# A change to a kernel

A Trainium2 kernel in raw Bass. Each change is traced through the code before it is run; then its result is given, and at the end why.

## The inputs

The reference program's inputs, by name, type and shape:

~~~text
x: float32 [4, 256, 128]
ctx_1024: float32 [4, 256, 128]
L0_attn_Wq: float32 [128, 128]
L0_attn_Wk: float32 [128, 128]
L0_attn_Wv: float32 [128, 128]
L0_attn_Wo: float32 [128, 128]
L0_xattn_W_kv: float32 [128, 256]
L0_xattn_W_q: float32 [128, 128]
L0_xattn_W_proj: float32 [128, 128]
L0_xattn_b_proj: float32 [128]
L0_ffn_gate_w: float32 [128, 8]
L0_ffn_w1: float32 [8, 128, 512]
L0_ffn_b1: float32 [8, 512]
L0_ffn_w2: float32 [8, 512, 128]
L0_ffn_b2: float32 [8, 128]
~~~

## The kernel

This version passes the check below. Parts that the changes do not touch are left out, as marked.

~~~python
from contextlib import ExitStack
import concourse.bass as bass
from concourse import mybir
ALU = mybir.AluOpType
ACT = mybir.ActivationFunctionType
AX_X = mybir.AxisListType.X
F32 = mybir.dt.float32
BF16 = mybir.dt.bfloat16
U32 = mybir.dt.uint32
NB, S, D = 4, 256, 128
P = 128
NT = S // P
NH, HD = 16, 8
NG, GH = 4, 4
NE, TOPK, FF = 8, 2, 512
NC = FF // P
NPART = 3
BLOCK = NPART * HD
ROWS = NPART * BLOCK
NFILL = NPART * NPART
MAXROW = ROWS
VW = 32
VC = HD + 1
NPAIR = NG // 2
SCALE = float(HD) ** -0.5
EPS = 1e-5
NHID = 4
NA = 3
UP_EARLY = 8
WARM = 10
EARLY_WARM = 16
MASKED = -2.0 ** 100
LARGEST = 2.0 ** 126
FFN_STEPS = ((-11, "u0"), (-10, "u1"), (-9, "u2"), (-8, "u3"), (-4, "u4"), (-3, "u5"), (-2, "u6"), (-1, "u7"),
             (1, "g0 g1"), (2, "d0 g2 d1"), (3, "d2 g3"), (4, "g4 g5 d3 d4"), (5, "s0 g6 g7 d5"), (6, "u8 d6"),
             (8, "d7 u9 d8"), (9, "s1 u10 d9 u11 d10 d11 s2"),
             (10, "u12 u13 d12 u14 d13 u15 d14 d15 s3"))
LAG = 11
NJOB = 2 * NB
GRP_UNITS = (3, 4)
def plan():
    extra, row_of = {}, {}
    def put(half, *step):
        extra.setdefault(half, []).append(step)
    start = [("keep_warm", 0, 2), ("ln_stats", 0, 0), ("constants", 0, 0), ("ln_apply", 0, 0), ("ln_turn", 0, 0),
             ("ln_stats", 0, 1), ("constants", 0, 1), ("ln_apply", 0, 1), ("qk_self", 0, 0), ("ln_stats", 0, 2),
             ("ln_stats", 0, 3), ("ln_turn", 0, 1), ("qk_cast", 0, 0), ("qk_self", 0, 1), ("stack_put", 0, 0), ("ctx_turn", 1, 0),
             ("ctx_turn", 1, 1), ("keep_warm", 0, 0), ("stack_fill", 0, 0), ("stack_get", 0, 0), ("k_cross", 1, 0),
             ("v_cross", 1, 0), ("keep_warm", 0, 1), ("stack_put", 0, 1), ("stack_fill", 0, 1), ("stack_get", 0, 1),
             ("ln_apply", 0, 2)]
    put(0, "ln_turn", 0, 2)
    put(1, "ln_apply", 0, 3)
    put(1, "v_self", 0, 0)
    put(2, "qk_self", 0, 2)
    put(3, "rope", 0, 2)
    put(3, "ln_turn", 0, 3)
    put(4, "k_cross", 1, 1)
    put(5, "qk_self", 0, 3)
    put(6, "v_cross", 1, 1)
    put(7, "ctx_turn", 1, 2)
    put(7, "max_turn", 0, 0)
    put(7, "max_rows", 0, 0)
    put(8, "rope", 0, 3)
    put(9, "k_cross", 1, 2)
    put(9, "ctx_turn", 1, 3)
    put(10, "v_cross", 1, 2)
    put(12, "k_cross", 1, 3)
    put(13, "v_cross", 1, 3)
    put(6, "stack_write", 0, 2, 1)
    put(9, "stack_write", 0, 2, 0)
    put(9, "stack_read", 0, 2, 1)
    put(10, "stack_read", 0, 2, 0)
    put(13, "stack_write", 0, 3, 1)
    put(14, "stack_write", 0, 3, 0)
    put(16, "stack_read", 0, 3, 1)
    put(16, "stack_read", 0, 3, 0)
    for b in range(NB):
        put(16 + 3 * b, "k_split", 1, b)
# ... lines 79 to 101 left out
    last = 2 * NG * NJOB + LAG
# ... lines 103 to 111 left out
    order = list(start)
    for half in range(last + 24):
        units = []
        for kind, m in (("scores_max", half), ("scores_exp", half - LAG)):
# ... lines 116 to 135 left out
        for _ in range(uses.get(kind, 0)):
# ... lines 137 to 140 left out
        st = dict(kind=kind, s=s, b=b, g=g[0] if g else 0, u=g[1] if len(g) > 1 else 0, misc=misc, unit=0,
                  norm=norms.get(kind, 0))
# ... lines 143 to 150 left out
    return steps, a_unit, b_unit
def heads_of(g):
    k, j = divmod(g, 2)
    return [k * 2 * GH + 2 * i + j for i in range(GH)]
def unit_of(s, g, u):
    heads = heads_of(g)
    if s == 0 and u == 0:
        return heads, 0
    if s == 0:
        return heads[2 * (u - 1):2 * u], 1
    return heads[2 * (u % 2):2 * (u % 2) + 2], u // 2
def a_units_until(job):
    return sum(NG * GRP_UNITS[j // NB] for j in range(job + 1))
def b_units_until(group):
    return sum(GRP_UNITS[n // (NG * NB)] for n in range(group + 1))
def build(nc, x, ctx_in, w_self, w_cross, b_proj, rope, gate_w, w1_biases, w2, out):
    steps, a_total, b_total = plan()
    use = {(st["kind"], st["s"], st["b"]): st["misc"] for st in steps if st["misc"]}
    scratch = nc.dram_tensor("scratch", [2, NB, 2, NPART, P, S], BF16).ap()
    with ExitStack() as ctx:
        def sb(name, shape, dt=F32):
            return ctx.enter_context(nc.sbuf_tensor(name, shape, dt))
        def sem(name):
            return ctx.enter_context(nc.semaphore(name))
        def sems(name, n=NB):
            return [sem(f"{name}{i}") for i in range(n)]
        res = sb("res", [P, NB, NT, D])
        ctx_tok = sb("ctx_tok", [P, NB, NT, D])
        wQK = sb("wQK", [P, 4, D])
# ... lines 180 to 185 left out
        ident16 = sb("ident16", [P, P], BF16)
        mask16 = sb("mask16", [P, GH, P], BF16)
# ... lines 188 to 197 left out
        xnT = sb("xnT", [P, NB, S])
        ctxT = sb("ctxT", [P, NB, S])
        rot = sb("rot", [P, 2, 2, 2, S])
        kc = sb("kc", [P, NB, S])
        hid = sb("hid", [P, NHID, NC, S])
        parts = hid[:, 0:3].rearrange("p n c t -> p (n c t)").bitcast(BF16).rearrange(
            "p (b w i t) -> p b w i t", b=NB, w=2, i=NPART)
        parts_ctx = sb("parts_ctx", [P, NB, NPART, S], BF16)
        stackQ = sb("stackQ", [MAXROW + 2, NB, NH, S], BF16)
        stackK = sb("stackK", [MAXROW + 2, NB, NH, S], BF16)
        ones16 = sb("ones16", [P, S], BF16)
        V = sb("V", [P, 2, NB, NT, NH // 2, 3 * VC])
        def values_in(s, b):
            both = V[:, s, b].rearrange("p t m c -> p (t m) c")
            whole = both[:, :, 0:HD]
            return bass.AP(whole.tensor, whole.offset, [whole.ap[0], whole.ap[1], [2 * VC, 2], [1, HD]])
        negmax = sb("negmax", [P, NB, NH, NT])
        maxT = sb("maxT", [NT * NH, NB, 2, P], BF16)
        E = sb("E", [P, 3, GH, NT, S])
        oT = sb("oT", [P, 2, NPAIR, S])
        rden = sb("rden", [P, 2, NT * NH])
        oN = sb("oN", [P, 2, NT, D])
        oNT = sb("oNT", [P, 2, S])
        seqsum = sb("seqsum", [P, NB, 1])
        small = sb("small", [P, NB, 8, NE])
        top_i = sb("top_i", [P, NB, NE], U32)
        b2all = sb("b2all", [P, TOPK, D])
        NW = 6
        w1s = sb("w1s", [P, NW, FF + NC])
        w2s = sb("w2s", [P, NW, NC, D])
        psA = ctx.enter_context(nc.psum_tensor("psA", [P, NA, 512], F32))
        psB = ctx.enter_context(nc.psum_tensor("psB", [P, 2, 512], F32))
        psV = ctx.enter_context(nc.psum_tensor("psV", [P, 512], F32))
        psM = ctx.enter_context(nc.psum_tensor("psM", [P, 2, 512], F32))
        def own_q(b):
            return 32 if b == 0 else 16
        def own_k(b):
            return 16 * NFILL if b < 2 else 16 * NPART
        def up_bank(q):
            if q < UP_EARLY:
                return psA[:, q % 2]
            return (psA[:, 0], psA[:, 1], psB[:, 0], psB[:, 1])[(q - UP_EARLY) % 4]
        def qk_banks(b):
            return psA[:, 1:3] if b == 1 else psB
        def sum_bank(b):
            return psA[:, 2] if b % 2 == 0 else psV
        x_in, ctx_loaded = sems("x_in"), sem("ctx_loaded")
        wQK_in, wVO_in, wC_in, rope_in = sem("wQK_in"), sem("wVO_in"), sem("wC_in"), sem("rope_in")
        gate_in, bproj_in = sem("gate_in"), sem("bproj_in")
        ident_set, row_mask_set, consts, v_init, v_zeroed = sem("ident_set"), sem("row_mask_set"), sem("consts"), sem("v_init"), sem("v_zeroed")
        ones16_set, ones_in = sem("ones16_set"), sem("ones_in")
        misc_full, misc_taken = sems("misc_full", 2), sems("misc_taken", 2)
        var_ready, rstd_ready, xn_ready = sem("var_ready"), sem("rstd_ready"), sem("xn_ready")
        parts_k_self, parts_q_self = sems("parts_k_self"), sems("parts_q_self")
        scr_k_self, scr_q_self, scr_q_rest = sems("scr_k_self"), sems("scr_q_self"), sem("scr_q_rest")
        parts_k, parts_q, scr_k = sems("parts_k"), sems("parts_q"), sems("scr_k")
        rope_first, qk_full = sem("rope_first"), sem("qk_full")
        first_sum, first_rest = sem("first_sum"), sem("first_rest")
        q_in, k_in, maxrow_in = sems("q_in"), sems("k_in"), sems("maxrow_in")
        a_full, a_taken = sem("a_full"), sem("a_taken")
        b_full, b_taken = sem("b_full"), sem("b_taken")
        v_full, v_taken = sem("v_full"), sem("v_taken")
        probs_ready = sem("probs_ready")
        seqrep, bias_added = sem("seqrep"), sem("bias_added")
        chosen, weights_ready = sem("chosen"), sem("weights_ready")
# ... lines 263 to 267 left out
        dve_own, pool_own = sem("dve_own"), sem("pool_own")
        def thrice(s, b, i, n):
            src = scratch[s, b, 0, i:i + n]
            return bass.AP(src.tensor, src.offset, [[NH * S, n * HD], [0, NPART], [1, NH * S]])
        block = ctx.enter_context(nc.Block())
        @block.sync
        def _(sp):
            for b in range(NB):
                sp.dma_start(res[:, b], x[b].rearrange("(t p) d -> p t d", p=P)).then_inc(x_in[b], 16)
                if b == 0:
                    sp.dma_start(wQK[:, :, :], w_self[:, 0:4, :]).then_inc(wQK_in, 16)
                    sp.dma_start(rope_sb[:, :, :], rope).then_inc(rope_in, 16)
            sp.dma_start(ctx_tok[:, :, :, :],
                         ctx_in.rearrange("b (t p) d -> p (b t) d", p=P)).then_inc(ctx_loaded, 16)
# ... lines 282 to 285 left out
            def write_parts(s, b, which, src, done):
                sp.dma_start(scratch[s, b, which].rearrange("i p t -> p i t"), src).then_inc(done, 16)
            def read_q(s, b):
                sp.dma_start(stackQ[0:ROWS, b], thrice(s, b, 0, NPART)).then_inc(q_in[b], 16)
            def fill_k(b, i, r, ready):
                sp.wait_ge(ready, r + 1)
                sp.dma_start(stackK[i * BLOCK + r:(i + 1) * BLOCK:NPART, b], parts[:, b, 1, r]).then_inc(k_in[b], 16)
            def fill_q(b, i, r, ready):
                sp.wait_ge(ready, i + 1)
                sp.dma_start(stackQ[i * BLOCK + r:(i + 1) * BLOCK:NPART, b], parts[:, b, 0, i]).then_inc(q_in[b], 16)
            def read_k(s, b):
                src = scratch[s, b, 1]
                by_part = bass.AP(src.tensor, src.offset, [[NH * S, HD], [P * S, NPART], [1, NH * S]])
                for i in range(NPART):
                    r = i * NPART * HD
                    sp.dma_start(stackK[r:r + NPART * HD, b], by_part).then_inc(k_in[b], 16)
            sp.wait_ge(ones16_set, 1)
            for i in range(2):
# ... lines 304 to 306 left out
            for st in steps:
# ... lines 308 to 310 left out
                        for i in range(NPART):
                            fill_k(b, i, r, parts_k_self[b])
                if kind == "stack_fill" and s == 1:
                    for i in range(NPART):
                        for r in range(NPART):
                            fill_q(b, i, r, parts_q[b])
                if kind == "stack_get" and b == 1:
                    sp.wait_ge(scr_q_self[b], 16)
                    read_q(s, b)
                if kind == "stack_write":
                    which = st["g"]
                    sp.wait_ge((parts_q_self[b], parts_k_self[b])[which], NPART)
                    write_parts(s, b, which, parts[:, b, which], (scr_q_self[b], scr_k_self[b])[which])
                if kind == "stack_read":
                    which = st["g"]
                    sp.wait_ge((scr_q_self[b], scr_k_self[b])[which], 16)
                    if which == 1:
                        read_k(s, b)
                    else:
                        read_q(s, b)
                if kind == "stack_write_k":
                    sp.wait_ge(parts_k[b], NPART)
                    write_parts(s, b, 1, parts_ctx[:, b], scr_k[b])
                if kind == "stack_read_k":
                    sp.wait_ge(b_full, b_units_until(NG * (b + 1) - 1))
                    sp.wait_ge(scr_k[b], 16)
                    read_k(s, b)
# ... lines 338 to 366 left out
        def _(pool):
            own = [0]
            def then(ins):
                own[0] += 1
                ins.then_inc(pool_own, 1)
                pool.wait_ge(pool_own, own[0])
            def split(src, dst, ready):
                pool.tensor_copy(dst[:, 0], src).then_inc(ready, 1)
                pool.wait_ge(ready, 1)
                then(pool.tensor_tensor(src, src, dst[:, 0], ALU.subtract))
                pool.tensor_copy(dst[:, 1], src).then_inc(ready, 1)
                pool.wait_ge(ready, 2)
                pool.tensor_tensor(dst[:, 2], src, dst[:, 1], ALU.subtract).then_inc(ready, 1)
            def causal(m, sign):
                pool.affine_select(out=m[:, :, :], in_=m[:, :, :], compare_op=ALU.is_ge, fill=MASKED, base=0,
                                   pattern=[[0, GH], [-sign, P]], channel_multiplier=sign).then_inc(consts, 1)
            then(pool.memset(neg_half[:, :], -0.5))
            then(pool.memset(ident[:, :], 0.0))
# ... lines 385 to 387 left out
            v_pairs = V[:, :, :, :, :, :].rearrange("p w b t m c -> p (w b t m) c")
            pool.memset(v_pairs[:, :, HD:VC], 1.0).then_inc(v_init, 1)
            pool.memset(v_pairs[:, :, 3 * VC - 1:3 * VC], 1.0).then_inc(v_init, 1)
            pool.memset(ones[:, :], 1.0).then_inc(consts, 1)
            pool.memset(euler[:, :], 2.718281828459045).then_inc(consts, 1)
            pool.memset(ident16[:, :], 0.0)
            then(pool.memset(row_mask[:, :], 0.0))
            then(pool.memset(mask16[:, :, :], 0.0))
            def rsqrt_var(n, b):
                pool.wait_ge(var_ready, n + 1)
                then(pool.tensor_scalar(rstd[:, b, :], mv[:, b, :, 1], EPS, None, ALU.add))
                pool.tensor_tensor(rstd[:, b, :], rstd[:, b, :], neg_half[:, :], ALU.pow).then_inc(rstd_ready, 1)
                pool.wait_ge(rstd_ready, n + 1)
            for st in steps:
                kind, s, b, g, misc = st["kind"], st["s"], st["b"], st["g"], st["misc"]
                if kind == "ln_stats":
                    rsqrt_var(st["norm"], b)
                if kind == "constants" and b == 0:
                    pool.affine_select(out=ident16[:, :], in_=ident16[:, :], compare_op=ALU.not_equal, fill=1.0, base=0,
                                       pattern=[[-1, P]], channel_multiplier=1).then_inc(consts, 1)
                    causal(mask16, 1)
                    pool.wait_ge(consts, 4)
                    pool.tensor_copy(row_mask[:, P:S], mask16[:, 0, :]).then_inc(row_mask_set, 1)
                if kind == "constants" and b == 1:
                    pool.memset(v_pairs[:, :, VC:2 * VC], 0.0).then_inc(v_init, 1)
                    then(pool.memset(mask16T[:, :, :], 0.0))
                    causal(mask16T, -1)
                if kind == "rope":
                    pool.wait_ge(rope_first, b + 1)
                    for w, ready in ((1, parts_k_self[b]), (0, parts_q_self[b])):
                        cs, sn = rot[:, b % 2, 0, w], rot[:, b % 2, 1, w]
                        then(pool.tensor_tensor(cs, cs, sn, ALU.add))
                        split(cs, parts[:, b, w], ready)
                if kind == "q_cross":
                    bank, k = misc[0]
                    pool.wait_ge(misc_taken[bank], k)
                    split(rot[:, b % 2, 0, 0], parts[:, b, 0], parts_q[b])
# ... lines 425 to 427 left out
                    pool.tensor_tensor(res[:, b], res[:, b],
                                       bproj[:, :].rearrange("p (o d) -> p o d", o=1).to_broadcast([P, NT, D]),
                                       ALU.add).then_inc(bias_added, 1)
                if kind == "k_split":
                    for bank, k in use[("k_cross", s, b)]:
# ... lines 433 to 439 left out
                if kind == "moe_up" and s == 0 and g == 0:
# ... lines 441 to 445 left out
                    both = b2all[:, 0:1, :].to_broadcast([P, NT, D])
                    pool.tensor_tensor(res[:, b], res[:, b], both, ALU.add).then_inc(bias2_added, 1)
        @block.vector
        def _(dve):
            own = [0]
            def then(ins):
                own[0] += 1
                ins.then_inc(dve_own, 1)
                dve.wait_ge(dve_own, own[0])
            def split(src, dst, ready):
                dve.tensor_copy(dst[:, 0], src).then_inc(ready, 1)
                dve.wait_ge(ready, 1)
                then(dve.tensor_tensor(src, src, dst[:, 0], ALU.subtract))
                dve.tensor_copy(dst[:, 1], src).then_inc(ready, 1)
                dve.wait_ge(ready, 2)
                dve.tensor_tensor(dst[:, 2], src, dst[:, 1], ALU.subtract).then_inc(ready, 1)
            def rope_terms(banks, out, sem_done):
                as_is, turned = (banks[:, n].rearrange("p (w t) -> p w t", w=2) for n in range(2))
                dve.tensor_tensor(out[:, 0], as_is, rope_sb[:, 0:1, :].to_broadcast([P, 2, S]), ALU.mult)
                dve.tensor_tensor(out[:, 1], turned, rope_sb[:, 1:2, :].to_broadcast([P, 2, S]),
                                  ALU.mult).then_inc(sem_done, 1)
            dve.memset(psV[:, :], 0.0).then_inc(v_zeroed, 1)
            for st in steps:
                kind, s, b, g, misc, unit = st["kind"], st["s"], st["b"], st["g"], st["misc"], st["unit"]
                job = s * NB + b
                if kind == "ln_stats":
                    if s == 0:
                        dve.wait_ge(x_in[b], 16)
                    for t in range(NT):
# ... lines 475 to 480 left out
                if kind == "ln_apply":
                    dve.wait_ge(rstd_ready, st["norm"] + 1)
                    for t in range(NT):
                        last = dve.tensor_scalar(xn[:, b, t, :], res[:, b, t, :], mv[:, b, t, 0:1], rstd[:, b, t:t + 1],
                                                 ALU.subtract, ALU.mult)
                    last.then_inc(xn_ready, 1)
                if kind == "rope" or (kind == "qk_self" and b < 2):
                    if b == 0:
                        dve.wait_ge(rope_in, 16)
                    dve.wait_ge(qk_full, b + 1)
                    if b >= 2:
                        dve.wait_ge(parts_q_self[b - 2], NPART)
                    rope_terms(qk_banks(b), rot[:, b % 2], rope_first)
                    if b < 2:
                        dve.wait_ge(rope_first, b + 1)
                        if b == 0:
                            both = ((1, parts_k_self[b]), (0, parts_q_self[b]))
                            for w, ready in both:
                                dve.tensor_tensor(rot[:, b, 0, w], rot[:, b, 0, w], rot[:, b, 1, w],
                                                  ALU.add).then_inc(first_sum, 1)
                            for n, (w, ready) in enumerate(both):
                                dve.wait_ge(first_sum, n + 1)
                                dve.wait_ge(ready, 1)
                                dve.tensor_tensor(rot[:, b, 0, w], rot[:, b, 0, w], parts[:, b, w, 0],
                                                  ALU.subtract).then_inc(first_rest, 1)
                            for n, (w, ready) in enumerate(both):
                                dve.wait_ge(first_rest, n + 1)
                                dve.wait_ge(ready, 2)
                                dve.tensor_tensor(parts[:, b, w, 2], rot[:, b, 0, w], parts[:, b, w, 1],
                                                  ALU.subtract).then_inc(ready, 1)
                            continue
                        for w, ready in ((1, parts_k_self[b]), (0, parts_q_self[b])):
                            cs = rot[:, b, 0, w]
                            then(dve.tensor_tensor(cs, cs, rot[:, b, 1, w], ALU.add))
                            split(cs, parts[:, b, w], ready)
                if kind == "scores_max":
                    u, bank = st["u"], unit % NA
                    dve.wait_ge(a_full, unit + 1)
                    heads, t = unit_of(s, g, u)
                    nh = len(heads)
                    scores = psA[:, bank].rearrange("p (h k) -> p h k", h=nh)
                    if s == 0:
# ... lines 523 to 525 left out
                        if unit >= 2:
                            dve.wait_ge(a_taken, unit - 1)
                        for i, h in enumerate(heads):
                            last = dve.tensor_tensor_reduce(out=masked[:, unit % 2, i * keys:(i + 1) * keys], in0=scores[:, i, 0:keys],
# ... lines 530 to 533 left out
                        continue
                    dve.tensor_reduce(negmax[:, b, heads[0]:heads[-1] + 1:2, t], scores, AX_X, ALU.max, negate=True).then_inc(a_taken, 1)
                if kind == "max_rows":
                    bank, k = use[("max_turn", s, b)][0]
# ... lines 538 to 554 left out
                if kind == "o_proj":
# ... lines 556 to 559 left out
                    y = psM[:, bank, 0:S].rearrange("p (t d) -> p t d", t=NT)
                    dve.tensor_tensor(res[:, b], res[:, b], y, ALU.add).then_inc(misc_taken[bank], 1)
                    dve.wait_ge(misc_taken[bank], k)
                if kind == "route_mean":
# ... lines 564 to 586 left out
                if kind == "moe_up" and 2 * (b * TOPK + s) + g < UP_EARLY:
                    n = b * TOPK + s
                    q = 2 * n + g
                    if q == 0:
                        for i in range(NB):
                            dve.wait_ge(q_in[i], own_q(i) + 16 * NFILL)
                    dve.wait_ge(up_full, q + 1)
                    dve.tensor_copy(hid[:, n % NHID, 2 * g:2 * g + 2, :],
                                    up_bank(q).rearrange("p (c t) -> p c t", c=2)).then_inc(up_taken, 1)
                if kind == "moe_out":
                    dve.wait_ge(down_done, 2 * TOPK * (b + 1))
                    dve.wait_ge(bias2_added, b + 1)
                    dve.tensor_tensor(res[:, b], res[:, b], sum_bank(b)[:, 0:S].rearrange("p (t d) -> p t d", t=NT),
                                      ALU.add).then_inc(y_taken, 1)
        @block.scalar
        def _(act):
            for st in steps:
                kind, s, b, g, misc, unit = st["kind"], st["s"], st["b"], st["g"], st["misc"], st["unit"]
                job = s * NB + b
                if kind == "ln_turn":
                    bank, k = misc[0]
                    act.wait_ge(misc_full[bank], k)
                    if s < 2:
                        act.activation(xnT[:, b, :], psM[:, bank, 0:S], ACT.Copy).then_inc(misc_taken[bank], 1)
                    else:
                        act.activation(xnT[:, b, :], psM[:, bank, 0:S], ACT.Copy,
                                       accum_out=seqsum[:, b, 0:1]).then_inc(misc_taken[bank], 1)
                if kind == "qk_cast":
                    for n, done in enumerate((first_sum, first_rest)):
                        for m, (w, ready) in enumerate(((1, parts_k_self[b]), (0, parts_q_self[b]))):
                            act.wait_ge(done, m + 1)
                            act.activation(parts[:, b, w, n], rot[:, b, 0, w], ACT.Copy).then_inc(ready, 1)
                if kind == "stack_put" and b == 0:
                    act.wait_ge(parts_q_self[b], 2)
                    act.dma_start(scratch[0, b, 0, 0:2].rearrange("i p t -> p i t"),
                                  parts[:, b, 0, 0:2]).then_inc(scr_q_self[b], 16)
                    act.wait_ge(parts_q_self[b], NPART)
                    act.dma_start(scratch[0, b, 0, 2], parts[:, b, 0, 2]).then_inc(scr_q_rest, 16)
                if kind == "stack_put" and b == 1:
                    act.wait_ge(parts_q_self[b], NPART)
                    act.dma_start(scratch[0, b, 0].rearrange("i p t -> p i t"),
                                  parts[:, b, 0]).then_inc(scr_q_self[b], 16)
                if kind == "stack_get" and b == 0:
                    act.wait_ge(scr_q_self[b], 16)
                    act.dma_start(stackQ[0:2 * BLOCK, b], thrice(0, b, 0, 2)).then_inc(q_in[b], 16)
                    act.wait_ge(scr_q_rest, 16)
                    act.dma_start(stackQ[2 * BLOCK:ROWS, b], thrice(0, b, 2, 1)).then_inc(q_in[b], 16)
                if kind == "ctx_turn":
                    bank, k = misc[0]
                    act.wait_ge(misc_full[bank], k)
                    act.activation(ctxT[:, b, :], psM[:, bank, 0:S], ACT.Copy).then_inc(misc_taken[bank], 1)
                if kind in ("v_self", "v_cross"):
                    bank, k = misc[0]
                    act.wait_ge(misc_full[bank], k)
                    act.activation(values_in(s, b),
                                   psM[:, bank, 0:S].rearrange("p (m j d) -> p m j d", j=2, d=HD),
                                   ACT.Copy).then_inc(misc_taken[bank], 1)
                if kind == "k_cross":
                    bank, k = misc[0]
                    act.wait_ge(misc_full[bank], k)
                    act.activation(kc[:, b], psM[:, bank, 0:S], ACT.Copy).then_inc(misc_taken[bank], 1)
                if kind == "q_cross":
                    bank, k = misc[0]
                    act.wait_ge(misc_full[bank], k)
                    act.wait_ge(parts_q_self[2 + b] if b < 2 else parts_q[b - 2], NPART)
                    act.activation(rot[:, b % 2, 0, 0], psM[:, bank, 0:S], ACT.Copy).then_inc(misc_taken[bank], 1)
                if kind == "scores_exp":
                    grp = job * NG + g
                    u, bank = st["u"], unit % 2
                    if grp >= 3 and u == 0:
                        act.wait_ge(v_full, grp - 2)
                    act.wait_ge(b_full, unit + 1)
                    if s == 0 and u < 2:
                        dst = E[:, grp % 3, 2 * u:2 * u + 2, 0, :]
# ... lines 661 to 666 left out
                if kind == "values" and g % 2 == 1:
                    grp = job * NG + g
                    act.wait_ge(v_full, grp + 1)
                    if g == 1 and job >= 2:
                        for bank, k in use[("o_turn", *divmod(job - 2, NB))]:
                            act.wait_ge(misc_full[bank], k)
                    act.activation(oT[:, job % 2, g // 2, :], psV[:, 0:S], ACT.Copy).then_inc(v_taken, 1)
                if kind == "o_back":
                    bank, k = misc[0]
                    act.wait_ge(misc_full[bank], k)
                    act.activation(oNT[:, job % 2, :], psM[:, bank, 0:S], ACT.Copy).then_inc(misc_taken[bank], 1)
                if kind in ("moe_up", "moe_gelu"):
                    n = b * TOPK + s
# ... lines 680 to 694 left out
        def _(pe):
            def misc_free(bank, k):
                if k > 1:
                    pe.wait_ge(misc_taken[bank], k - 1)
            def taken(kind, s, b):
                for bank, k in use[(kind, s, b)]:
                    pe.wait_ge(misc_taken[bank], k)
            def turn(src, bank):
                for t in range(NT):
                    last = pe.transpose(psM[:, bank, t * P:(t + 1) * P], src[:, t, :], ident[:, :])
                return last
            for st in steps:
# ... lines 707 to 711 left out
                if kind == "ln_turn":
                    if s == 0 and b == 0:
                        pe.wait_ge(ident_set, 1)
                    pe.wait_ge(xn_ready, st["norm"] + 1)
                    turn(xn[:, b], bank).then_inc(misc_full[bank], 1)
                if kind == "qk_self":
                    if b == 0:
                        pe.wait_ge(wQK_in, 16)
                    taken("ln_turn", 0, b)
                    if b >= 2:
                        pe.wait_ge(rope_first, 2 * b - 3)
                    for w in range(4):
                        last = pe.matmul(qk_banks(b)[:, w // 2, w % 2 * S:(w % 2 + 1) * S], wQK[:, w, :], xnT[:, b, :],
                                         start=True, stop=True)
                    last.then_inc(qk_full, 1)
                if kind == "v_self":
                    if b == 0:
                        pe.wait_ge(wVO_in, 16)
                    for t in range(NT):
# ... lines 731 to 737 left out
                if kind == "k_cross":
# ... lines 739 to 741 left out
                    pe.matmul(psM[:, bank, 0:S], wC[:, 1, :], ctxT[:, b, :], start=True,
                              stop=True).then_inc(misc_full[bank], 1)
                if kind == "v_cross":
                    for t in range(NT):
                        last = pe.matmul(psM[:, bank, t * P:(t + 1) * P], ctxT[:, b, t * P:(t + 1) * P], wC[:, 2, :],
                                         start=True, stop=True)
                    last.then_inc(misc_full[bank], 1)
                if kind == "q_cross":
                    taken("ln_turn", 1, b)
                    pe.matmul(psM[:, bank, 0:S], wC[:, 0, :], xnT[:, b, :], start=True,
                              stop=True).then_inc(misc_full[bank], 1)
                if kind == "keep_warm" and b == 2:
                    pe.wait_ge(ones16_set, 1)
                    for _ in range(EARLY_WARM):
                        pe.matmul(psA[:, 0, 0:S], ones16[:, 0:P], ones16[:, :], start=True, stop=True)
                if kind == "keep_warm" and b < 2:
                    pe.wait_ge(consts, 4)
                    for _ in range(WARM):
                        pe.matmul(psA[:, 0], ident16[:, :], mask16[:, :, :].rearrange("p h k -> p (h k)"), start=True,
                                  stop=True)
                if kind == "scores_max":
                    u, bank = st["u"], unit % NA
                    if g == 0 and u == 0:
                        pe.wait_ge(q_in[b], own_q(b) + 16 * NFILL * s)
                        pe.wait_ge(k_in[b], own_k(b) + 16 * NPART * s)
                    if unit >= NA:
                        pe.wait_ge(a_taken, unit - NA + 1)
                    elif unit > 0:
                        pe.wait_ge(rope_first, 2)
                    heads, t = unit_of(s, g, u)
                    keys = (t + 1) * P if s == 0 else S
                    for i, h in enumerate(heads):
                        last = pe.matmul(psA[:, bank, i * keys:(i + 1) * keys], stackQ[0:ROWS, b, h, t * P:(t + 1) * P],
                                         stackK[0:ROWS, b, h, 0:keys], start=True, stop=True)
                    last.then_inc(a_full, 1)
                if kind == "max_turn":
                    pe.wait_ge(a_taken, a_units_until(job))
                    pe.transpose(psM[0:NT * NH, bank, 0:P], negmax[:, b], ident[:, :]).then_inc(misc_full[bank], 1)
                if kind == "scores_exp":
                    u, bank = st["u"], unit % 2
                    if g == 0 and u == 0:
                        pe.wait_ge(maxrow_in[b], 32 * (s + 1))
                    if unit >= 2:
                        pe.wait_ge(b_taken, unit - 1)
                    if s == 0:
                        heads, t, q0 = (heads_of(g)[2 * u:2 * u + 2], 0, 0) if u < 2 else (heads_of(g), 1, P)
# ... lines 788 to 791 left out
                    if unit == 0:
                        pe.wait_ge(ones_in, 32)
                        pe.wait_ge(consts, 5)
                    if unit < 2:
                        pe.wait_ge(rope_first, NB)
                    for i, h in enumerate(heads):
                        last = pe.matmul(psB[:, bank, i * n:(i + 1) * n], stackK[:, b, h, t * P:(t + 1) * P],
# ... lines 799 to 824 left out
                if kind == "o_turn":
                    pe.wait_ge(v_taken, NPAIR * (job + 1))
                    for t in range(NT):
                        for i in range(NPAIR):
# ... lines 829 to 831 left out
                if kind == "o_back":
                    taken("o_turn", s, b)
                    turn(oN[:, job % 2], bank).then_inc(misc_full[bank], 1)
                if kind == "o_proj":
                    taken("o_back", s, b)
# ... lines 837 to 841 left out
                if kind == "route":
# ... lines 843 to 845 left out
                    pe.matmul(psM[:, bank, 0:NE], xn[:, b, 0, :], gate_sb[:, :], start=True,
                              stop=True).then_inc(misc_full[bank], 1)
                if kind == "moe_up":
                    n = b * TOPK + s
# ... lines 850 to 884 left out
def kernel(x, ctx_1024, L0_attn_Wq, L0_attn_Wk, L0_attn_Wv, L0_attn_Wo, L0_xattn_W_kv, L0_xattn_W_q,
# ... lines 886 to 901 left out
    rope = np.stack([np.repeat(np.cos(angle), NH, axis=0), np.repeat(np.sin(angle) * sign, NH, axis=0)], axis=1)
# ... lines 903 to 912 left out
    args = [nc.dram_tensor(k, v.shape, mybir.dt.from_np(v.dtype), kind="ExternalInput").ap() for k, v in arrays.items()]
    out = nc.dram_tensor("out_dram", (NB, S, D), F32, kind="ExternalOutput").ap()
# ... lines 915 to 918 left out
~~~

## The check

Each version is built for the chip and then run in the instruction-level simulator with its race detector on. The run must end, and the outputs must be finite and agree with the reference within bounds. A version can fail by a data race, a semaphore race, a deadlock, NaN or inf, wrong values, a read of memory that it has not written, or a refusal by the build. The simulator fills memory that was never written with NaN and refuses most reads of bytes that still belong to an earlier tile. The race detector takes semaphore waits and drains, with what follows from them, as order. Queue order serves between TensorE's matmuls and transposes, except in the row-tile case below; on another engine it does not order a compute instruction's write after an earlier compute instruction's read, whatever the distance. It also counts as data races, when nothing orders them, two engines on one PSUM bank and 32-partition quadrant, reads included; two matmuls from different row tiles of one tiling mode into one bank and quadrant; and two Pool instructions in which different Q7 cores both read or both write the same 16 partitions, the cores being counted from each operand's start partition. A wait on an engine's compute instruction covers its earlier compute instructions. Most reads of SBUF or PSUM bytes last written under another tensor's name are refused, padding included.

## Change 1, to the kernel above

~~~diff
--- before.py
+++ after.py
@@ -27,8 +27,7 @@
 NHID = 4
 NA = 3
 UP_EARLY = 8
-WARM = 10
-EARLY_WARM = 16
+WARM = 16
 MASKED = -2.0 ** 100
 LARGEST = 2.0 ** 126
 FFN_STEPS = ((-11, "u0"), (-10, "u1"), (-9, "u2"), (-8, "u3"), (-4, "u4"), (-3, "u5"), (-2, "u6"), (-1, "u7"),
@@ -42,33 +41,37 @@
     extra, row_of = {}, {}
     def put(half, *step):
         extra.setdefault(half, []).append(step)
-    start = [("keep_warm", 0, 2), ("ln_stats", 0, 0), ("constants", 0, 0), ("ln_apply", 0, 0), ("ln_turn", 0, 0),
-             ("ln_stats", 0, 1), ("constants", 0, 1), ("ln_apply", 0, 1), ("qk_self", 0, 0), ("ln_stats", 0, 2),
-             ("ln_stats", 0, 3), ("ln_turn", 0, 1), ("qk_cast", 0, 0), ("qk_self", 0, 1), ("stack_put", 0, 0), ("ctx_turn", 1, 0),
-             ("ctx_turn", 1, 1), ("keep_warm", 0, 0), ("stack_fill", 0, 0), ("stack_get", 0, 0), ("k_cross", 1, 0),
-             ("v_cross", 1, 0), ("keep_warm", 0, 1), ("stack_put", 0, 1), ("stack_fill", 0, 1), ("stack_get", 0, 1),
-             ("ln_apply", 0, 2)]
-    put(0, "ln_turn", 0, 2)
-    put(1, "ln_apply", 0, 3)
+    start = [("keep_warm", 0, 0), ("ln_stats", 0, 0), ("constants", 0, 0), ("ln_apply", 0, 0), ("ln_turn", 0, 0),
+             ("ln_stats", 0, 1), ("constants", 0, 1), ("ln_apply", 0, 1), ("qk_self", 0, 0), ("ln_turn", 0, 1),
+             ("qk_cast", 0, 0), ("ln_stats", 0, 2), ("qk_self", 0, 1), ("stack_fill", 0, 0)]
+    start += [("q_select", 0, 0, g, u) for g in range(NG) for u in range(2)]
+    start += [("ln_apply", 0, 2), ("ln_stats", 0, 3), ("ln_turn", 0, 2), ("stack_put", 0, 1), ("stack_fill", 0, 1)]
+    put(0, "qk_self", 0, 2)
+    put(1, "rope", 0, 2)
     put(1, "v_self", 0, 0)
-    put(2, "qk_self", 0, 2)
-    put(3, "rope", 0, 2)
+    put(2, "stack_get", 0, 1)
+    put(2, "ln_apply", 0, 3)
+    put(2, "ctx_turn", 1, 0)
     put(3, "ln_turn", 0, 3)
-    put(4, "k_cross", 1, 1)
-    put(5, "qk_self", 0, 3)
+    put(3, "ctx_turn", 1, 1)
+    put(4, "qk_self", 0, 3)
+    put(5, "k_cross", 1, 0)
+    put(5, "v_cross", 1, 0)
+    put(6, "k_cross", 1, 1)
     put(6, "v_cross", 1, 1)
-    put(7, "ctx_turn", 1, 2)
     put(7, "max_turn", 0, 0)
+    put(5, "stack_write", 0, 2, 1)
+    put(7, "stack_write", 0, 2, 0)
     put(7, "max_rows", 0, 0)
+    put(8, "stack_read", 0, 2, 1)
+    put(8, "stack_read", 0, 2, 0)
     put(8, "rope", 0, 3)
+    put(8, "ctx_turn", 1, 2)
     put(9, "k_cross", 1, 2)
     put(9, "ctx_turn", 1, 3)
     put(10, "v_cross", 1, 2)
     put(12, "k_cross", 1, 3)
     put(13, "v_cross", 1, 3)
-    put(6, "stack_write", 0, 2, 1)
-    put(9, "stack_write", 0, 2, 0)
-    put(9, "stack_read", 0, 2, 1)
     put(10, "stack_read", 0, 2, 0)
     put(13, "stack_write", 0, 3, 1)
     put(14, "stack_write", 0, 3, 0)
@@ -214,6 +217,8 @@
         negmax = sb("negmax", [P, NB, NH, NT])
         maxT = sb("maxT", [NT * NH, NB, 2, P], BF16)
         E = sb("E", [P, 3, GH, NT, S])
+        one_hot = E[:, 2].rearrange("p h t s -> p (h t s)").bitcast(BF16)[:, 0:NH * 5 * BLOCK].rearrange(
+            "p (h c) -> p h c", h=NH)
         oT = sb("oT", [P, 2, NPAIR, S])
         rden = sb("rden", [P, 2, NT * NH])
         oN = sb("oN", [P, 2, NT, D])
@@ -230,15 +235,13 @@
         psV = ctx.enter_context(nc.psum_tensor("psV", [P, 512], F32))
         psM = ctx.enter_context(nc.psum_tensor("psM", [P, 2, 512], F32))
         def own_q(b):
-            return 32 if b == 0 else 16
+            return 0 if b == 0 else 16
         def own_k(b):
             return 16 * NFILL if b < 2 else 16 * NPART
         def up_bank(q):
             if q < UP_EARLY:
                 return psA[:, q % 2]
             return (psA[:, 0], psA[:, 1], psB[:, 0], psB[:, 1])[(q - UP_EARLY) % 4]
-        def qk_banks(b):
-            return psA[:, 1:3] if b == 1 else psB
         def sum_bank(b):
             return psA[:, 2] if b % 2 == 0 else psV
         x_in, ctx_loaded = sems("x_in"), sem("ctx_loaded")
@@ -249,10 +252,12 @@
         misc_full, misc_taken = sems("misc_full", 2), sems("misc_taken", 2)
         var_ready, rstd_ready, xn_ready = sem("var_ready"), sem("rstd_ready"), sem("xn_ready")
         parts_k_self, parts_q_self = sems("parts_k_self"), sems("parts_q_self")
-        scr_k_self, scr_q_self, scr_q_rest = sems("scr_k_self"), sems("scr_q_self"), sem("scr_q_rest")
+        scr_k_self, scr_q_self = sems("scr_k_self"), sems("scr_q_self")
         parts_k, parts_q, scr_k = sems("parts_k"), sems("parts_q"), sems("scr_k")
         rope_first, qk_full = sem("rope_first"), sem("qk_full")
         first_sum, first_rest = sem("first_sum"), sem("first_rest")
+        one_hot_zeroed, one_hot_set = sem("one_hot_zeroed"), sem("one_hot_set")
+        q_selected, q_copied = sem("q_selected"), sem("q_copied")
         q_in, k_in, maxrow_in = sems("q_in"), sems("k_in"), sems("maxrow_in")
         a_full, a_taken = sem("a_full"), sem("a_taken")
         b_full, b_taken = sem("b_full"), sem("b_taken")
@@ -314,9 +319,6 @@
                     for i in range(NPART):
                         for r in range(NPART):
                             fill_q(b, i, r, parts_q[b])
-                if kind == "stack_get" and b == 1:
-                    sp.wait_ge(scr_q_self[b], 16)
-                    read_q(s, b)
                 if kind == "stack_write":
                     which = st["g"]
                     sp.wait_ge((parts_q_self[b], parts_k_self[b])[which], NPART)
@@ -405,6 +407,11 @@
                 if kind == "constants" and b == 0:
                     pool.affine_select(out=ident16[:, :], in_=ident16[:, :], compare_op=ALU.not_equal, fill=1.0, base=0,
                                        pattern=[[-1, P]], channel_multiplier=1).then_inc(consts, 1)
+                    pool.wait_ge(one_hot_zeroed, 1)
+                    pool.wait_ge(consts, 3)
+                    middle = one_hot[:, :, 2 * BLOCK:3 * BLOCK].rearrange("p h (d r) -> p h d r", r=NPART)
+                    by_head = ident16[:, :].rearrange("p (d h o) -> p h d o", h=NH, o=1)
+                    pool.tensor_copy(middle, by_head.to_broadcast([P, NH, HD, NPART])).then_inc(one_hot_set, 1)
                     causal(mask16, 1)
                     pool.wait_ge(consts, 4)
                     pool.tensor_copy(row_mask[:, P:S], mask16[:, 0, :]).then_inc(row_mask_set, 1)
@@ -412,9 +419,11 @@
                     pool.memset(v_pairs[:, :, VC:2 * VC], 0.0).then_inc(v_init, 1)
                     then(pool.memset(mask16T[:, :, :], 0.0))
                     causal(mask16T, -1)
-                if kind == "rope":
+                if kind == "rope" or (kind == "qk_self" and b == 1):
                     pool.wait_ge(rope_first, b + 1)
                     for w, ready in ((1, parts_k_self[b]), (0, parts_q_self[b])):
+                        if b == 1 and w == 1:
+                            continue
                         cs, sn = rot[:, b % 2, 0, w], rot[:, b % 2, 1, w]
                         then(pool.tensor_tensor(cs, cs, sn, ALU.add))
                         split(cs, parts[:, b, w], ready)
@@ -465,6 +474,7 @@
                 dve.tensor_tensor(out[:, 1], turned, rope_sb[:, 1:2, :].to_broadcast([P, 2, S]),
                                   ALU.mult).then_inc(sem_done, 1)
             dve.memset(psV[:, :], 0.0).then_inc(v_zeroed, 1)
+            dve.memset(one_hot[:, :, :], 0.0).then_inc(one_hot_zeroed, 1)
             for st in steps:
                 kind, s, b, g, misc, unit = st["kind"], st["s"], st["b"], st["g"], st["misc"], st["unit"]
                 job = s * NB + b
@@ -490,7 +500,7 @@
                     dve.wait_ge(qk_full, b + 1)
                     if b >= 2:
                         dve.wait_ge(parts_q_self[b - 2], NPART)
-                    rope_terms(qk_banks(b), rot[:, b % 2], rope_first)
+                    rope_terms(psB, rot[:, b % 2], rope_first)
                     if b < 2:
                         dve.wait_ge(rope_first, b + 1)
                         if b == 0:
@@ -509,10 +519,9 @@
                                 dve.tensor_tensor(parts[:, b, w, 2], rot[:, b, 0, w], parts[:, b, w, 1],
                                                   ALU.subtract).then_inc(ready, 1)
                             continue
-                        for w, ready in ((1, parts_k_self[b]), (0, parts_q_self[b])):
-                            cs = rot[:, b, 0, w]
-                            then(dve.tensor_tensor(cs, cs, rot[:, b, 1, w], ALU.add))
-                            split(cs, parts[:, b, w], ready)
+                        cs = rot[:, b, 0, 1]
+                        then(dve.tensor_tensor(cs, cs, rot[:, b, 1, 1], ALU.add))
+                        split(cs, parts[:, b, 1], parts_k_self[b])
                 if kind == "scores_max":
                     u, bank = st["u"], unit % NA
                     dve.wait_ge(a_full, unit + 1)
@@ -616,21 +625,19 @@
                         for m, (w, ready) in enumerate(((1, parts_k_self[b]), (0, parts_q_self[b]))):
                             act.wait_ge(done, m + 1)
                             act.activation(parts[:, b, w, n], rot[:, b, 0, w], ACT.Copy).then_inc(ready, 1)
-                if kind == "stack_put" and b == 0:
-                    act.wait_ge(parts_q_self[b], 2)
-                    act.dma_start(scratch[0, b, 0, 0:2].rearrange("i p t -> p i t"),
-                                  parts[:, b, 0, 0:2]).then_inc(scr_q_self[b], 16)
-                    act.wait_ge(parts_q_self[b], NPART)
-                    act.dma_start(scratch[0, b, 0, 2], parts[:, b, 0, 2]).then_inc(scr_q_rest, 16)
-                if kind == "stack_put" and b == 1:
+                if kind == "q_select":
+                    pair = 2 * g + st["u"]
+                    h = heads_of(g)[2 * st["u"]]
+                    act.wait_ge(q_selected, pair + 1)
+                    act.activation(stackQ[0:ROWS, b, h:h + 3:2, :],
+                                   psA[0:ROWS, pair % NA].rearrange("p (h t) -> p h t", h=2), ACT.Copy).then_inc(q_copied, 1)
+                if kind == "stack_put":
                     act.wait_ge(parts_q_self[b], NPART)
                     act.dma_start(scratch[0, b, 0].rearrange("i p t -> p i t"),
                                   parts[:, b, 0]).then_inc(scr_q_self[b], 16)
-                if kind == "stack_get" and b == 0:
+                if kind == "stack_get":
                     act.wait_ge(scr_q_self[b], 16)
-                    act.dma_start(stackQ[0:2 * BLOCK, b], thrice(0, b, 0, 2)).then_inc(q_in[b], 16)
-                    act.wait_ge(scr_q_rest, 16)
-                    act.dma_start(stackQ[2 * BLOCK:ROWS, b], thrice(0, b, 2, 1)).then_inc(q_in[b], 16)
+                    act.dma_start(stackQ[0:ROWS, b], thrice(s, b, 0, NPART)).then_inc(q_in[b], 16)
                 if kind == "ctx_turn":
                     bank, k = misc[0]
                     act.wait_ge(misc_full[bank], k)
@@ -718,10 +725,10 @@
                     if b == 0:
                         pe.wait_ge(wQK_in, 16)
                     taken("ln_turn", 0, b)
-                    if b >= 2:
-                        pe.wait_ge(rope_first, 2 * b - 3)
+                    if b > 0:
+                        pe.wait_ge(rope_first, b)
                     for w in range(4):
-                        last = pe.matmul(qk_banks(b)[:, w // 2, w % 2 * S:(w % 2 + 1) * S], wQK[:, w, :], xnT[:, b, :],
+                        last = pe.matmul(psB[:, w // 2, w % 2 * S:(w % 2 + 1) * S], wQK[:, w, :], xnT[:, b, :],
                                          start=True, stop=True)
                     last.then_inc(qk_full, 1)
                 if kind == "v_self":
@@ -750,24 +757,35 @@
                     taken("ln_turn", 1, b)
                     pe.matmul(psM[:, bank, 0:S], wC[:, 0, :], xnT[:, b, :], start=True,
                               stop=True).then_inc(misc_full[bank], 1)
-                if kind == "keep_warm" and b == 2:
+                if kind == "keep_warm":
                     pe.wait_ge(ones16_set, 1)
-                    for _ in range(EARLY_WARM):
+                    for _ in range(WARM):
                         pe.matmul(psA[:, 0, 0:S], ones16[:, 0:P], ones16[:, :], start=True, stop=True)
-                if kind == "keep_warm" and b < 2:
-                    pe.wait_ge(consts, 4)
-                    for _ in range(WARM):
-                        pe.matmul(psA[:, 0], ident16[:, :], mask16[:, :, :].rearrange("p h k -> p (h k)"), start=True,
-                                  stop=True)
+                if kind == "q_select":
+                    pair = 2 * g + st["u"]
+                    if pair == 0:
+                        pe.wait_ge(one_hot_set, 1)
+                    if pair >= NA:
+                        pe.wait_ge(q_copied, pair - NA + 1)
+                    for i in range(NPART):
+                        if pair == 0:
+                            pe.wait_ge(parts_q_self[b], i + 1)
+                        for n, h in enumerate(heads_of(g)[2 * st["u"]:2 * st["u"] + 2]):
+                            first = (2 - i) * BLOCK
+                            last = pe.matmul(psA[0:ROWS, pair % NA, n * S:(n + 1) * S], one_hot[:, h, first:first + ROWS],
+                                             parts[:, b, 0, i], start=(i == 0 and n == 0), stop=(i == NPART - 1),
+                                             skip_group_check=True)
+                    last.then_inc(q_selected, 1)
                 if kind == "scores_max":
                     u, bank = st["u"], unit % NA
                     if g == 0 and u == 0:
-                        pe.wait_ge(q_in[b], own_q(b) + 16 * NFILL * s)
+                        if job > 0:
+                            pe.wait_ge(q_in[b], own_q(b) + 16 * NFILL * s)
                         pe.wait_ge(k_in[b], own_k(b) + 16 * NPART * s)
                     if unit >= NA:
                         pe.wait_ge(a_taken, unit - NA + 1)
-                    elif unit > 0:
-                        pe.wait_ge(rope_first, 2)
+                    else:
+                        pe.wait_ge(q_copied, 2 * NG)
                     heads, t = unit_of(s, g, u)
                     keys = (t + 1) * P if s == 0 else S
                     for i, h in enumerate(heads):
~~~

### Trace

1. The hunks in order.
- `WARM = 16`; `EARLY_WARM` goes.
- `plan`: new `start` with eight `q_select` steps. The `put` lines move, among them `put(8, "stack_read", 0, 2, 0)`.
- `one_hot`: a BF16 view over `E[:, 2]`.
- `own_q(0)` becomes 0; `qk_banks` goes.
- Semaphores: `scr_q_rest` goes; `one_hot_zeroed`, `one_hot_set`, `q_selected`, `q_copied` come.
- SP: `stack_get` b=1 goes.
- Pool: fills `one_hot` from `ident16`; takes the q half of the b=1 rope.
- DVE: memset of `one_hot`; `psB` for all q/k; only the k half for b=1.
- ACT: `q_select` copies psA to `stackQ[0:ROWS, 0]`; `stack_put` and `stack_get` serve b=1.
- PE: `qk_self` waits `rope_first` b; `keep_warm` is simplified; `q_select` matmuls write psA; `scores_max` waits change.

2. `one_hot` size and writers. 16 heads * 5 * 24 = 1920 BF16 = 3840 bytes, inside the 4*2*256*4 = 8192 bytes of `E[:, 2]`. DVE zeroes all of it, `one_hot_zeroed` reaches 1, and Pool waits for that. Pool also waits `consts` 3: `ones`, `euler` and the `ident16` select, in one engine's order, make exactly 3. The two causal increments come later (4, then 5). The copy writes head h, columns 48..71, as d*3+r, from `ident16` column d*16+h. PE waits `one_hot_set`. The name in memory stays `E`. Closed.

3. Does `q_select` build the rows that the DMA built? For i=0 `first` is 48, so the nonzero columns land on rows 0..23; i=1 starts at 24 and gives rows 24..47; i=2 starts at 0 and gives rows 48..71. Row i*24+d*3+r receives part i, row d*16+h, which is what `thrice` reads. Two heads of 256 columns fill one 512-column bank. `start` holds only at i=0, n=0. The Trainium skill (PSUM) says that this clears the bits of the whole bank over the written quadrants, so n=1 at i=0 overwrites and later parts add. Each sum has one nonzero term, so the BF16 copy loses nothing. Closed.

4. Banks of `q_select`. Pairs 0..7 use banks 0,1,2,0,1,2,0,1. Pair 3 waits `q_copied` 1, pair 7 waits 5. ACT waits `q_selected` pair+1 and reads `psA[0:72]`. For a middle trip, pair 4 uses bank 1 and waits for `q_copied` 2, the copy of pair 1. `scores_max` units 0 to 2 wait `q_copied` 8, so every copy is finished before these banks are overwritten, and `stackQ[:, 0]` is written. That replaces the wait on `q_in[0]`. Heads are `h:h+3:2`, two of them, matching `heads_of(g)[2u:2u+2]`. Closed.

5. Does `E[:, 2]` get overwritten by `scores_exp` of group 2 while PE still reads `one_hot`? ACT writes E, and ACT has passed `q_selected` 8 first. Closed by that wait.

6. The split of the b=1 rope. Pool waits `rope_first` 2 and touches `rot[:, 1, 0, 0]`; DVE touches `rot[:, 1, 0, 1]`. They are disjoint. For b=3 DVE rewrites all of `rot[:, 1]` after `parts_q_self[1]` reaches 3, which now comes from Pool and says nothing of DVE's last k read. Is that read unordered with the write? After that read DVE runs `ln_stats` 3, Pool waits `var_ready` and raises `rstd_ready`, and DVE waits for it in `ln_apply` 3 at half 2, before `rope` 3 at half 8. A wait on an engine's compute instruction covers its earlier compute instructions. Closed, with `ln_stats`' own increment among lines left out.

7. `psB`. `qk_self` b waits `rope_first` b, so b=1 waits for the reads of b=0, and b=3 for those of rope 2 at half 1. `scores_exp` units 0 and 1 wait `rope_first` 4. Does the start order deadlock? PE's `q_select` needs `parts_q_self[0]` up to 3: `qk_cast` on ACT precedes ACT's `q_select`, and DVE gives the third increment inside `qk_self` 0. Closed.

8. The removed waits on `consts` 4 in `keep_warm`. The remaining warm matmuls read only `ones16`, for which `ones16_set` is kept. `scores_exp` still waits `consts` 5. Closed.

9. The moved `stack_write` and `stack_read` lines for b=2. The added read lines are `put(8, "stack_read", 0, 2, 1)` and `put(8, "stack_read", 0, 2, 0)`. Removed are the old writes at 6 and 9 and the k read at 9. The context line `put(10, "stack_read", 0, 2, 0)` is not removed. Is the q read of b=2 then planned twice? `put` appends without looking for duplicates, so half 8 and half 10 both hold it. How `extra` is merged into `order` is partly left out, but nothing printed drops a step.

10. SP at half 8: `sp.wait_ge((scr_q_self[b], scr_k_self[b])[which], 16)`, then `read_q(0, 2)` writes `stackQ[0:72, 2]` and adds 16 to `q_in[2]`. At half 10 the same wait holds already, and `read_q(0, 2)` writes the same 72 rows again and adds 16 more. Is there a wait on `q_in[2]` on SP between the two? The `stack_read` branch has only the scratch wait, and halves 8 to 10 plan no other SP step in the printed `put` lines. The Trainium skill (DMA) states that two DMAs through the same queue are not ordered in completion and that only the completion semaphore orders them. So two DMA writes to the same SBUF bytes stand unordered: a write-after-write race, on every schedule.

11. Consequences on the semaphore. PE's `scores_max` for job 2 waits `q_in[2]` at `own_q(2)` = 16, while 32 arrive. Either DMA, or a mixture of their engines' increments, may meet that wait, and the second write may run beside the matmul reads of `stackQ[:, 2]`. For cross attention the wait is 16 + 144 = 160, while the total is 176, so nine fills are no longer all covered. Values would be identical for the duplicate itself, so wrong numbers are not the first sign.

12. The other batches: b=1 has one `stack_get` (16 against 16), b=3 one `stack_read` (16 against 16), b=0 none (0 and then 144). Only b=2 disagrees.

13. Ranking. The double DMA write to `stackQ[0:72, 2]` is certain and is met when the second transfer is issued, before PE reaches job 2. Each transfer's write precedes its own increment, so the data race comes ahead of the ambiguous `q_in[2]` wait, which is the second candidate. Nothing earlier was found in the start sequence. The forecast is a data race on `stackQ`.

Verdict before the run: it fails with a data race (chance of passing: 4 in 100).

### Result

The version failed with a data race.

~~~text
RaceCondition: Single-core race (core 0)
WRITE(stackQ) without proper synchronization with prior op WRITE(stackQ) that updates q_in2 to 16, but this WRITE only waited on q_in2 >= 0. Both are SDMA packets (numbered per (queue, engine) ring, over the whole run, in the order their producers registered them): prior is packets on HWDGE queue of SP (qSPDynamicHW) engines 0,1,2,3,4,5,6,7,8,9,10,11 (#38 on engine 0); current is packets on HWDGE queue of SP (qSPDynamicHW) engines 0,1,2,3,4,5,6,7,8,9,10,11 (#39 on engine 0): same ring (engine 0), but no packet from #38 up to (not including) #39 carries DMB or WB, and a bit on the later packet  [cut]
Prior Instruction I-114 :  SP DMACopy wait:S[scr_q_self2]>=16 out=[dt.bfloat16@stackQ_set+8192:[[16384, 72], [1, 1], [1, 4096]]] in=[dt.bfloat16@scratch_set+393216:[[4096, 24], [0, 3], [1, 4096]]] queue=qSPDynamicHW mode=Copy oob_is_err=True cce_op=AluOpType.bypass single_packet=False ant_dge_precooked=False  update:S[q_in2]+=16
Current Instruction I-116 :  SP DMACopy wait:S[scr_q_self2]>=16 out=[dt.bfloat16@stackQ_set+8192:[[16384, 72], [1, 1], [1, 4096]]] in=[dt.bfloat16@scratch_set+393216:[[4096, 24], [0, 3], [1, 4096]]] queue=qSPDynamicHW mode=Copy oob_is_err=True cce_op=AluOpType.bypass single_packet=False ant_dge_precooked=False  update:S[q_in2]+=16
~~~

## Trying a fix

Steps 9 and 10 found it: I-114 and I-116 are the `read_q` copies of halves 8 and 10, packets #38 and #39 on engine 0 of SP's queue, writing `stackQ` under `scr_q_self2` alone. The current write had waited on `q_in2` only for 0, although the prior raises it to 16.

~~~diff
--- before.py
+++ after.py
@@ -73,5 +73,4 @@
     put(12, "k_cross", 1, 3)
     put(13, "v_cross", 1, 3)
-    put(10, "stack_read", 0, 2, 0)
     put(13, "stack_write", 0, 3, 1)
     put(14, "stack_write", 0, 3, 0)
~~~

With the half 10 line gone, `q_in[2]` receives 16 for self attention and 160 with the nine later fills, as `own_q(2)` counts. The read at half 8 follows the write planned at half 7 and the wait on `scr_q_self[2]`, so the earlier placement survives. No other printed step is doubled. The risk left is a fault that the first one hid, perhaps around `q_select`, the split rope or the reuse of `E`; the printed waits appear to cover these. Chance of passing: 88 in 100.

The patched version passed the check.

The run confirms that dropping the half 10 read clears the race and that 16 increments suit the waits on `q_in[2]`; the patched version was not run on a chip. The patch cures the fault: one of two identical writes goes and no wait is added. It gives up nothing of the change, which keeps its read at half 8. Dropping the half 8 q read instead would also leave one, at the older place. No run tested a hunk alone.

## Why change 1 failed

The deciding rule comes from the Trainium skill's DMA page: a DMA's write is not ordered after an earlier DMA's write merely because both run on one queue; a wait for the first one's full completion count orders them. Within one ring a later write does come after an earlier read, but here both transfers write the same bytes of `stackQ`, so a wait is needed between them even though the data are the same. Before the change the plan held a single q read of b=2, at half 10, so no second write existed and the count matched `own_q(2)`.

On a chip the two transfers carry identical bytes, so their mutual overlap alone changes nothing. The counts do harm: 32 arrive where the first wait asks 16, so increments of both transfers can fill it before either has landed. The cross wait of 16 + 144 = 160 is met while 16 of 176 increments are missing, so a fill may be unfinished when PE reads. Both follow from the DMA page; not run.

The trace in hindsight. The forecast was right, and by the real cause. Steps 9 and 10 decided it, and they hold. The recounted figures hold as well: 3840 bytes for `one_hot`, 16 against 32, and 160 against 176. Step 9 rested on the left-out merge of `extra` into `order`, and step 6 on the left-out increment in `ln_stats`; the result settles the first, and the patched version's pass settles the second for the checker only. The second candidate, the over-full `q_in[2]` of step 11, goes with the deleted line, so the patched version lacks it.

To carry over. When a change moves steps of an append-only plan, match each added line with its removed counterpart, and count the increments planned for each semaphore against its waits. An increment beyond the count of a wait is safe when it is ordered after the wait or after the increments that the wait counted; the second q read of b=2 was ordered after neither.
